# Performer linear attention with modulated layer norm and top-2 LoRA feed-forward

A Trainium2 kernel in Tile, and a series of changes to it. Each change is traced through the code, then its result is given.

The kernel walks over token blocks of 512, and for each block over eight steps, each covering two 128-token chunks of one group of four heads. In a step the TensorEngine computes scores in the `pa` banks, key sums in `ps` and outputs in `py`, while projections, layer norms, routing and the feed-forward of neighbouring blocks are interleaved by `run_full`, `amid` and `behind`. The running state `S[g]` carries the sums of earlier chunks, and the quotient of numerator and denominator is formed after a round trip through DRAM tiles. PSUM is shared through four `mm` slots, two `side` slots and the two `pa` banks, and SBUF tiles rotate through the slots of their tags. Tile's dependencies order readers and writers, and `keep_written_order` adds an edge that keeps each engine's instructions in the order in which the code writes them.

## The inputs

The reference program's inputs, by name, type and shape:

~~~text
L0_attn_x: float32 [2, 2048, 256]
L0_attn_W_attn: float32 [256, 768]
L0_attn_b_attn: float32 [768]
L0_attn_W_proj: float32 [256, 256]
L0_attn_b_proj: float32 [256]
L0_attn_omega: float32 [16, 128]
L0_ffn_Wg: float32 [4, 256]
L0_ffn_bg: float32 [4]
L0_ffn_Wi: float32 [1024, 256]
L0_ffn_Wo: float32 [256, 1024]
L0_ffn_A: float32 [4, 4, 256]
L0_ffn_B: float32 [4, 1024, 4]
L0_c: float32 [2, 256]
L0_wmod: float32 [256, 1536]
~~~

## The kernel

This version passes the check below.

~~~python
import math
from contextlib import ExitStack
import concourse.bass as bass
import concourse.tile as tile
from concourse import mybir
from concourse.masks import make_identity, make_lower_triangular, make_upper_triangular
from concourse._compat import with_exitstack
FP = mybir.dt.float32
AF = mybir.ActivationFunctionType
ALU = mybir.AluOpType
AX = mybir.AxisListType
P = 128
NH = 16
DH = 16
LN_EPS = 1e-5
DEN_EPS = 1e-6
def keep_written_order(tc):
    before = {}
    order = mybir.DependencyInfo(mybir.DependencyClass.NoSync, mybir.DependencyReason.DATA)
    for ins in list(tc.nc.cur_bb.bb.instructions):
        if ins.engine in before:
            tc.add_manual_dep(ins, before[ins.engine].name, order, reason="written order")
        before[ins.engine] = ins
@with_exitstack
def kernel_body(
    ctx: ExitStack,
    tc: tile.TileContext,
    x: bass.AP,
    w_attn: bass.AP,
    b_attn: bass.AP,
    w_proj: bass.AP,
    b_proj: bass.AP,
    omega: bass.AP,
    wgT: bass.AP,
    bg: bass.AP,
    wiT: bass.AP,
    woT: bass.AP,
    aT: bass.AP,
    bT: bass.AP,
    cT: bass.AP,
    wmod: bass.AP,
    out: bass.AP,
):
    nc = tc.nc
    B, T, C = x.shape
    KC = C // P
    M = omega.shape[1]
    E = wgT.shape[1]
    ER = aT.shape[1]
    R_ = ER // E
    F = wiT.shape[1]
    NF = F // P
    TB = 512
    NT = TB // P
    NBLK = T // TB
    NG = 4
    HG = NH // NG
    HW = 2 * DH
    VW = DH + 1
    CH = 8
    CG = P // 4
    W0, RHO = ER, ER + 1
    TH = TB // 2
    RG = 4
    assert M == P and KC == 2 and C == NH * DH and ER + 2 <= HW and RG * HW == P
    const = ctx.enter_context(tc.tile_pool(name="const", bufs=1))
    work = ctx.enter_context(tc.tile_pool(name="work", bufs=2))
    dram = ctx.enter_context(
        tc.tile_pool(name="dram", bufs=2, space=bass.MemoryType.DRAM)
    )
    psum = ctx.enter_context(tc.tile_pool(name="psum", bufs=4, space=bass.MemoryType.PSUM))
    def mm_tile(name):
        return psum.tile([P, TB], FP, tag="mm", name=name)
    def side_tile(name):
        return psum.tile([P, TB], FP, tag="side", name=name, bufs=2)
    N = B * NBLK
    st = {}
    def load(i, pieces=1):
        b, blk = divmod(i, NBLK)
        xt = work.tile([P, NT, C], FP, tag="xt", name=f"xt{i}", bufs=5)
        src = x[b, blk * TB : (blk + 1) * TB, :].rearrange("(t p) c -> p t c", p=P)
        n = NT // pieces
        for t in range(0, NT, n):
            nc.sync.dma_start(xt[:, t : t + n, :], src[:, t : t + n, :])
        st[i] = {"x": xt}
    w_sb = const.tile([P, KC, 3 * C], FP, name="w_sb")
    wi_sb = const.tile([P, KC, F], FP, name="wi_sb")
    wga_sb = const.tile([P, KC, E + ER], FP, name="wga_sb")
    bg_bc = const.tile([P, E], FP, name="bg_bc")
    bqk = const.tile([P, 4], FP, name="bqk")
    bv_bc = const.tile([P, C], FP, name="bv_bc")
    lb_sb = const.tile([P, F], FP, name="lb_sb")
    los = [const.tile([P, NT, RG, HW], FP, name=f"los{n}") for n in range(2)]
    om = const.tile([P, M], FP, name="om")
    wp_g = [const.tile([P, KC, C], FP, name=f"wp_g{b}") for b in range(B)]
    wo_g = [const.tile([P, NF, C], FP, name=f"wo_g{b}") for b in range(B)]
    bp_g = [const.tile([P, C], FP, name=f"bp_g{b}") for b in range(B)]
    modT = const.tile([P, 12, B], FP, name="modT")
    scale1 = const.tile([P, 2, KC, B], FP, name="scale1")
    ct_sb = const.tile([P, KC, B], FP, name="ct_sb")
    nc.sync.dma_start(ct_sb, cT.rearrange("(k p) b -> p k b", p=P))
    load(0, NT)
    wm = []
    for n in range(6):
        wm.append(work.tile([P, KC, C], FP, tag="g", name=f"wm{n}", bufs=NF))
    wmv = wmod.rearrange("(k p) n -> p k n", p=P)
    wav = w_attn.rearrange("(k p) n -> p k n", p=P)
    for n in (0, 1):
        nc.scalar.dma_start(wm[n], wmv[:, :, n * C : (n + 1) * C])
    cs = const.tile([P, KC, B], FP, name="cs")
    sig = const.tile([P, KC, B], FP, name="sig")
    nc.scalar.activation(sig, ct_sb, AF.Exp, scale=-1.0)
    nc.scalar.dma_start(bqk, b_attn[0 : 2 * C].rearrange("(c p) -> p c", p=P))
    for n in (1, 0):
        nc.scalar.dma_start(w_sb[:, :, n * C : (n + 1) * C], wav[:, :, n * C : (n + 1) * C])
    nc.vector.memset(om, -0.5)
    nc.vector.tensor_scalar_add(sig, sig, 1.0)
    nc.vector.reciprocal(sig, sig)
    nc.vector.tensor_mul(cs, ct_sb, sig)
    for j in range(HG):
        nc.sync.dma_start(om[2 * DH * j : 2 * DH * j + DH, :], omega)
    nc.sync.dma_start(w_sb[:, :, 2 * C : 3 * C], wav[:, :, 2 * C : 3 * C])
    nc.sync.dma_start(bv_bc, b_attn[2 * C : 3 * C].partition_broadcast(P))
    load(1)
    ident = const.tile([P, P], FP, name="ident")
    make_identity(nc, ident)
    lnm = const.tile([P, 1], FP, name="lnm")
    nc.vector.memset(lnm, -0.5 * math.log(M))
    mhalf = const.tile([P, NT], FP, name="mhalf")
    nc.vector.memset(mhalf, -0.5)
    def twice(ap):
        return ap.rearrange("p (j d) -> p j d", d=DH).unsqueeze(2).to_broadcast([P, HG, 2, DH])
    def halves(ap):
        return ap.rearrange("p (j s d) -> p j s d", s=2, d=DH)
    dup = work.tile([P, 2, P], FP, tag="rho", name="dup", bufs=1)
    for g in range(2):
        nc.gpsimd.tensor_copy(halves(dup[:, g, :]), twice(ident[:, g * P // 2 : (g + 1) * P // 2]))
    second_row = work.tile([P, P], FP, tag="kt", name="second_row")
    nc.vector.memset(halves(second_row[:])[:, :, 0, :], 0.0)
    nc.vector.memset(halves(second_row[:])[:, :, 1, :], 1.0)
    on_second = const.tile([P, 2], FP, name="on_second")
    nc.vector.tensor_mul(second_row, second_row, ident)
    nc.vector.tensor_reduce(on_second[:, 0:1], second_row, AX.X, ALU.add)
    nc.vector.tensor_scalar(on_second[:, 1:2], on_second[:, 0:1], -1.0, 1.0, ALU.mult, ALU.add)
    causal = [const.tile([P, P], FP, name=f"causal{n}") for n in range(2)]
    make_upper_triangular(nc, causal[0], val=1.0, diag=True)
    make_lower_triangular(nc, causal[1], val=1.0, diag=True)
    pa = [psum.tile([P, TB], FP, tag=f"pa{n}", name=f"pa{n}", bufs=1) for n in range(2)]
    spread = const.tile([2 * HW, P], FP, name="spread")
    tie = const.tile([P, E, E], FP, name="tie")
    csb = []
    def constants():
        for n in range(2):
            nc.vector.memset(pa[n], 0.0)
            nc.gpsimd.memset(los[n], 0.0)
        for b in range(B):
            csb.append(work.tile([P, KC, P], FP, tag="r", name=f"csb{b}"))
            nc.vector.tensor_copy(csb[b], cs[:, :, b : b + 1].to_broadcast([P, KC, P]))
        for n, w in ((0, W0), (1, RHO)):
            r0 = n * HW
            nc.vector.tensor_copy(
                spread[r0 : r0 + HW, :],
                ident[r0 : r0 + HW, r0 + w : r0 + w + 1].to_broadcast([HW, P]),
            )
        nc.vector.memset(tie, 0.0)
        for e in range(1, E):
            nc.vector.memset(tie[:, e, 0:e], 1.0)
    def load_more(s):
        if s == 0:
            for n in (3, 4, 2, 5):
                nc.sync.dma_start(wm[n], wmv[:, :, n * C : (n + 1) * C])
        elif s == 1:
            for b in range(B):
                nc.sync.dma_start(wp_g[b], w_proj.rearrange("(k p) n -> p k n", p=P))
                nc.sync.dma_start(bp_g[b], b_proj.partition_broadcast(P))
        elif s == 4:
            nc.sync.dma_start(wga_sb[:, :, 0:E], wgT.rearrange("(k p) n -> p k n", p=P))
            nc.sync.dma_start(wga_sb[:, :, E : E + ER], aT.rearrange("(k p) n -> p k n", p=P))
            nc.sync.dma_start(bg_bc, bg.partition_broadcast(P))
        elif s == 5:
            nc.sync.dma_start(wo_g[0], woT.rearrange("(k p) n -> p k n", p=P))
        elif s == 6:
            for j in range(RG):
                nc.sync.dma_start(lb_sb[HW * j : HW * j + ER, :], bT)
        elif s == 8:
            nc.sync.dma_start(wi_sb, wiT.rearrange("(k p) n -> p k n", p=P))
        elif s == 9:
            nc.sync.dma_start(wo_g[1], woT.rearrange("(k p) n -> p k n", p=P))
    def columns(which):
        pm = mm_tile(f"pm{which}")
        pmv = pm[:, 0 : 4 * B].rearrange("p (n b) -> p n b", b=B)
        for n in range(4):
            for k in range(KC):
                nc.tensor.matmul(
                    pmv[:, n, :],
                    wm[3 * which + n // 2][:, k, (n % 2) * P : (n % 2 + 1) * P],
                    cs[:, k, :],
                    start=(k == 0),
                    stop=(k == KC - 1),
                )
        nc.vector.tensor_copy(modT[:, 6 * which : 6 * which + 4, :], pmv)
        nc.vector.tensor_scalar_add(
            scale1[:, which], modT[:, 6 * which + 2 : 6 * which + 4, :], 1.0
        )
    def gate(b, gi):
        pg = mm_tile(f"pg{b}_{gi}")
        for k in range(KC):
            nc.tensor.matmul(
                pg[:, 0:C], csb[b][:, k, :], wm[2 + 3 * gi][:, k, :],
                start=(k == 0), stop=(k == KC - 1),
            )
        gt2 = work.tile([P, 2, C], FP, tag="rho", name=f"gate{b}_{gi}", bufs=1)
        sgn, row = gt2[:, 0, :], gt2[:, 1, :]
        nc.vector.tensor_scalar(sgn, pg[:, 0:C], 0.0, 2.0, ALU.is_ge, ALU.mult)
        nc.vector.tensor_scalar_add(sgn, sgn, -1.0)
        nc.vector.tensor_mul(row, pg[:, 0:C], sgn)
        nc.vector.scalar_tensor_tensor(row, row, 0.25, sgn, ALU.max, ALU.mult)
        if gi == 0:
            nc.vector.tensor_mul(
                wp_g[b], wp_g[b], row.unsqueeze(1).to_broadcast([P, KC, C])
            )
            nc.vector.tensor_mul(bp_g[b], bp_g[b], row)
        else:
            rows_g[b] = row
    rows_g = {}
    def gate_wo(b, f0, f1):
        for f in range(f0, f1, 2):
            nc.vector.tensor_mul(
                wo_g[b][:, f : f + 2, :], wo_g[b][:, f : f + 2, :],
                rows_g[b].unsqueeze(1).to_broadcast([P, 2, C]),
            )
    def ln_stats(src, nm):
        stats = work.tile([P, NT, 6], FP, tag="stats", name=f"stats{nm}")
        mv = work.tile([P, NT, 2], FP, tag="mv", name=f"mv{nm}")
        for t in range(NT):
            nc.vector.bn_stats(stats[:, t, :], src[:, t, :])
            nc.vector.bn_aggr(mv[:, t, :], stats[:, t, :])
        rstd = work.tile([P, NT], FP, tag="rstd", name=f"rstd{nm}")
        nc.vector.tensor_scalar_add(rstd, mv[:, :, 1], LN_EPS)
        nc.gpsimd.tensor_tensor(rstd, rstd, mhalf, ALU.pow)
        return mv, rstd
    def ln_apply(src, mv, rstd, nm):
        xh = work.tile([P, NT, C], FP, tag="xh", name=f"xh{nm}", bufs=1)
        for t in range(NT):
            nc.vector.tensor_scalar(
                xh[:, t, :], src[:, t, :], mv[:, t, 0:1], rstd[:, t : t + 1],
                ALU.subtract, ALU.mult,
            )
        return xh
    def to_channels(src, dst, b, which, nm):
        for k in range(KC):
            pt = (mm_tile if which else side_tile)(f"pt{nm}_{k}")
            for t in range(NT):
                nc.tensor.transpose(
                    pt[:, t * P : (t + 1) * P], src[:, t, k * P : (k + 1) * P], ident
                )
            parts = ((0, 1), (1, -1)) if which == 0 else ((None, 1),)
            for odd, step in parts:
                out, ins = (
                    ap if odd is None else
                    ap.rearrange("p (a o u) -> p a o u", o=2, u=P)[:, :, odd, :]
                    for ap in (dst[:, k, :], pt[:])
                )
                nc.vector.tensor_scalar(
                    out if step > 0 else out[:, :, ::-1], ins,
                    scale1[:, which, k, b : b + 1],
                    modT[:, 6 * which + k, b : b + 1],
                    ALU.mult, ALU.add,
                )
    def norm1_stats(i):
        st[i]["ln"] = ln_stats(st[i]["x"], f"a{i}")
    def norm1(i):
        s = st[i]
        s["xh"] = ln_apply(s["x"], *s["ln"], f"a{i}")
    def add_bias(i):
        s = st[i]
        nc.gpsimd.tensor_add(
            s["x"], s["x"], bp_g[i // NBLK][:].unsqueeze(1).to_broadcast([P, NT, C])
        )
    def channels1(i):
        s = st[i]
        s["hT"] = work.tile([P, KC, TB], FP, tag="hT", name=f"hT{i}", bufs=1)
        to_channels(s["xh"], s["hT"], i // NBLK, 0, f"a{i}")
        s["feat"], s["qd"] = {}, {}
    def query_key(i, n):
        s = st[i]
        pq = side_tile(f"pq{i}_{n}")
        for k in range(KC):
            nc.tensor.matmul(
                pq, w_sb[:, k, n * P : (n + 1) * P], s["hT"][:, k, :],
                start=(k == 0), stop=(k == KC - 1),
            )
        qs = work.tile([P, 2, TB], FP, tag="qs", name=f"qs{i}_{n}")
        nc.vector.tensor_scalar(
            qs[:, 0, :], pq, bqk[:, n : n + 1], 1.0 / math.sqrt(DH), ALU.add, ALU.mult
        )
        nc.scalar.activation(qs[:, 1, :], qs[:, 0, :], AF.Square)
        qd = dram.tile([2 * HG, 2, DH, TB], FP, tag="qd", name=f"qd{i}_{n}", bufs=4)
        nc.sync.dma_start(qd[:, 0], qs[:, 0, :])
        if i == 0:
            nc.scalar.dma_start(qd[:, 1], qs[:, 1, :])
        else:
            nc.sync.dma_start(qd[:, 1], qs[:, 1, :])
        s["qd"][n] = qd
    def bias_twice():
        pb = mm_tile("pb")
        for g in range(2):
            nc.tensor.matmul(pb[:, 4 * g : 4 * g + 4], dup[:, g, :], bqk, start=True, stop=True)
        st["bias"] = const.tile([P, 2, 4], FP, name="bias_twice")
        nc.vector.tensor_copy(st["bias"], pb[:, 0:8].rearrange("p (g n) -> p g n", n=4))
    def weights_twice(g, side, tag):
        wd = work.tile([P, KC, P], FP, tag=tag, name=f"wd{g}{side}", bufs=2 if tag == "y" else 1)
        c0 = side * C + g * P // 2
        for k in range(KC):
            nc.gpsimd.tensor_copy(halves(wd[:, k, :]), twice(w_sb[:, k, c0 : c0 + P // 2]))
        st["wd", g, side] = wd
    def features_at_once(g, side, tag):
        s = st[0]
        pq = mm_tile(f"pd{g}{side}")
        for k in range(KC):
            nc.tensor.matmul(
                pq, st["wd", g, side][:, k, :], s["hT"][:, k, :],
                start=(k == 0), stop=(k == KC - 1),
            )
        z = work.tile(
            [P, 2, TB], FP, tag=tag, name=f"z{g}{side}", bufs=2 if tag == "qs" else 1
        )
        nc.vector.tensor_scalar(
            z[:, 0, :], pq, st["bias"][:, g, 2 * side : 2 * side + 1], 1.0 / math.sqrt(DH),
            ALU.add, ALU.mult,
        )
        nc.scalar.activation(
            z[:, 1, :], z[:, 0, :], AF.Identity, scale=on_second[:, 0:1], bias=on_second[:, 1:2]
        )
        f = work.tile([P, TB], FP, tag=f"f{side}{g}", name=f"f0_{side}{g}", bufs=1)
        nc.vector.tensor_mul(f, z[:, 0, :], z[:, 1, :])
        s["feat"][side, g] = f
    def reload(i, n, hf):
        side, g = divmod(2 * n + hf, NG)
        f = work.tile([P, TB], FP, tag=f"f{side}{g}", name=f"f{i}_{side}{g}", bufs=1)
        nc.sync.dma_start(f, st[i]["qd"][n][hf * HG : (hf + 1) * HG].rearrange("j s d t -> (j s d) t"))
        st[i]["feat"][side, g] = f
    def values(i, t):
        s = st[i]
        if t == 0:
            s["v"] = work.tile([P, NT, NH, HW], FP, tag="v", name=f"v{i}")
            nc.gpsimd.memset(s["v"][:, :, :, DH:HW], 1.0)
        pv = side_tile(f"pv{i}_{t}")
        for k in range(KC):
            nc.tensor.matmul(
                pv[:, 0:C], s["hT"][:, k, t * P : (t + 1) * P], w_sb[:, k, 2 * C : 3 * C],
                start=(k == 0), stop=(k == KC - 1),
            )
        nc.vector.tensor_add(
            s["v"][:, t, :, 0:DH],
            pv[:, 0:C].rearrange("p (h d) -> p h d", d=DH),
            bv_bc[:].rearrange("p (h d) -> p h d", d=DH),
        )
    S, phi, turned, staged, y = {}, {}, {}, {}, {}
    def features(i, g, side):
        f = st[i]["feat"][side, g]
        pps = []
        for j in range(HG):
            pp = mm_tile(f"pp{i}_{g}{j}{side}")
            rs = slice(2 * DH * j, 2 * DH * (j + 1))
            nc.tensor.matmul(
                pp, om[rs, :], f[rs, :], start=True, stop=True, tile_position=(2 * DH * j, 0)
            )
            pps.append(pp)
        return i, g, side, pps
    def exponentials(i, g, side, pps):
        for j in range(HG):
            ph = work.tile(
                [P, TB], FP, tag=f"phi{side}", name=f"phi{i}_{g}{j}{side}", bufs=2 * HG
            )
            nc.scalar.activation(ph, pps[j], AF.Exp, bias=lnm)
            phi[i, g, side, j] = ph
    def carried(i, t):
        return (i % NBLK, t) != (NBLK - 1, NT - 1)
    def keys(i, g, t, tile):
        if not carried(i, t):
            return
        pk = tile(f"pk{i}_{g}{t}")
        for j in range(HG):
            nc.tensor.transpose(
                pk[:, j * P : (j + 1) * P], phi[i, g, 1, j][:, t * P : (t + 1) * P], ident
            )
        turned[i, g, t] = pk
    def keep_keys(i, g, t):
        if (i, g, t) in turned:
            kt = work.tile([P, HG, M], FP, tag="kt", name=f"kt{i}_{g}{t}")
            nc.scalar.copy(kt[:].rearrange("p h m -> p (h m)"), turned[i, g, t])
            turned[i, g, t] = kt
    def scores(*chunks):
        for j in range(HG):
            for i, g, t in sorted(chunks, key=lambda chunk: chunk[2] % 2):
                t0 = t * P
                for c in range(3, -1, -1) if t % 2 else range(4):
                    q0, q1 = (0, (c + 1) * CG) if t % 2 else (c * CG, P)
                    nc.tensor.matmul(
                        pa[t % 2][c * CG : (c + 1) * CG, j * P + q0 : j * P + q1],
                        phi[i, g, 1, j][:, t0 + c * CG : t0 + (c + 1) * CG],
                        phi[i, g, 0, j][:, t0 + q0 : t0 + q1],
                        start=True, stop=True,
                    )
    def mask(i, g, t):
        am = work.tile([P, HG, P], FP, tag="am", name=f"am{i}_{g}{t}")
        nc.vector.tensor_mul(
            am, pa[t % 2][:].rearrange("p (h q) -> p h q", h=HG),
            causal[t % 2][:].unsqueeze(1).to_broadcast([P, HG, P]),
        )
        staged[i, g, t] = am
    def outputs(i, g, ts):
        sums, ys = (side_tile(f"{nm}{i}_{g}{ts[0]}") for nm in ("ps", "py"))
        rows = [slice(j * HW, (j + 1) * HW) for j in range(HG)]
        cols = [slice(j * VW, (j + 1) * VW) for j in range(HG)]
        v = st[i]["v"]
        before, added = [], []
        for t in ts:
            s0 = (t % 2) * P
            ps, kt = sums[:, s0 : s0 + HG * VW], turned.pop((i, g, t), None)
            before.append(None if i % NBLK == 0 and t == 0 else S[g])
            if kt is None:
                continue
            for j in range(HG):
                for c in range(4):
                    cg = slice(c * CG, (c + 1) * CG)
                    nc.tensor.matmul(
                        ps[cg, cols[j]], kt[:, j, cg], v[:, t, g * HG + j, 0:VW],
                        start=True, stop=True,
                    )
            S[g] = work.tile([P, HG * VW], FP, tag=f"S{g}", name=f"S{i}_{g}{t}", bufs=3)
            added.append((S[g], ps, before[-1]))
        for new, ps, old in added:
            if old is None:
                nc.vector.tensor_copy(new, ps)
            else:
                nc.vector.tensor_add(new, ps, old)
        if ts[0] == 0:
            y[g] = work.tile([P, TB], FP, tag="y", name=f"y{i}_{g}")
        for t, state in zip(ts, before):
            tok = slice(t * P, (t + 1) * P)
            py, am = ys[:, (t % 2) * P : (t % 2 + 1) * P], staged.pop((i, g, t))
            for j in range(HG):
                nc.tensor.matmul(
                    py[rows[j], :], v[:, t, g * HG + j, :], am[:, j, :],
                    start=True, stop=state is None,
                )
            if state is not None:
                for j in range(HG):
                    nc.tensor.matmul(
                        py[j * HW : j * HW + VW, :], state[:, cols[j]], phi[i, g, 0, j][:, tok],
                        start=False, stop=True, tile_position=(0, j * HW),
                    )
        for t in ts:
            tok, py = slice(t * P, (t + 1) * P), ys[:, (t % 2) * P : (t % 2 + 1) * P]
            nc.scalar.copy(y[g][:, tok][:, ::-1] if t % 2 else y[g][:, tok], py)
        if ts[-1] == NT - 1:
            if g == 0:
                st[i]["ydr"] = dram.tile([NG, HG, 2, DH, TB], FP, tag="ydr", name=f"ydr{i}")
            nc.sync.dma_start(st[i]["ydr"][g].rearrange("j s d t -> (j s d) t"), y[g])
    def divide_load(i):
        s = st[i]
        den = work.tile([P, TB // CH], FP, tag="den", name=f"den{i}")
        nc.sync.dma_start(
            den, s["ydr"][:, :, 1, 0, :].rearrange("g j (c t) -> (g j) c t", c=CH)
        )
        num = work.tile([P, KC, TB], FP, tag="num", name=f"num{i}", bufs=1)
        for k in range(KC):
            nc.sync.dma_start(
                num[:, k, :],
                s["ydr"][2 * k : 2 * k + 2, :, 0].rearrange("g j d t -> (g j) d t"),
            )
        s["den"], s["yT"] = den, num
    def divide_invert(i):
        s = st[i]
        den = s["den"]
        nc.vector.tensor_scalar_add(den, den, DEN_EPS)
        nc.vector.reciprocal(den, den)
        rdr = dram.tile([NH, TB], FP, tag="rdr", name=f"rdr{i}")
        nc.sync.dma_start(rdr[:].rearrange("h (c t) -> (h c) t", c=CH), den)
        inv = work.tile([P, KC, TB], FP, tag="xh", name=f"inv{i}", bufs=1)
        for k in range(KC):
            nc.sync.dma_start(
                inv[:, k, :],
                rdr[k * 8 : (k + 1) * 8, :].unsqueeze(1).to_broadcast([8, DH, TB]),
            )
        s["inv"] = inv
    def divide(i):
        s = st[i]
        for k in range(KC):
            nc.vector.tensor_mul(s["yT"][:, k, :], s["yT"][:, k, :], s["inv"][:, k, :])
    def project(i, t0, t1):
        s = st[i]
        for t in range(t0, t1):
            po = side_tile(f"po{i}_{t}")
            for k in range(KC):
                nc.tensor.matmul(
                    po[:, 0:C], s["yT"][:, k, t * P : (t + 1) * P], wp_g[i // NBLK][:, k, :],
                    start=(k == 0), stop=(k == KC - 1),
                )
            nc.vector.tensor_add(s["x"][:, t, :], po[:, 0:C], s["x"][:, t, :])
    def norm2_stats(i):
        st[i]["ln"] = ln_stats(st[i]["x"], f"f{i}")
    def norm2(i):
        st[i]["xh"] = ln_apply(st[i]["x"], *st[i]["ln"], f"f{i}")
    def channels2(i):
        h2 = work.tile([P, KC, TB], FP, tag="h2", name=f"h2_{i}", bufs=1)
        to_channels(st[i]["xh"], h2, i // NBLK, 1, f"f{i}")
        st[i]["h2"] = h2
    def router(i):
        s = st[i]
        pr = side_tile(f"pr{i}")
        prv = pr[:, 0 : NT * (E + ER)].rearrange("p (t n) -> p t n", n=E + ER)
        for t in range(NT):
            for k in range(KC):
                for c in range(4):
                    t0 = t * P + c * CG
                    nc.tensor.matmul(
                        prv[c * CG : (c + 1) * CG, t, :],
                        s["h2"][:, k, t0 : t0 + CG], wga_sb[:, k, :],
                        start=(k == 0), stop=(k == KC - 1),
                    )
        lo = work.tile([P, NT, E, R_], FP, tag="lo", name=f"lo{i}")
        nc.vector.tensor_copy(
            lo[:].rearrange("p t e r -> p t (e r)"), prv[:, :, E : E + ER]
        )
        sc = work.tile([P, NT, E], FP, tag="sc", name=f"sc{i}")
        nc.vector.tensor_add(
            sc, prv[:, :, 0:E], bg_bc[:].unsqueeze(1).to_broadcast([P, NT, E])
        )
        red = work.tile([P, NT, 1], FP, tag="red", name=f"red{i}")
        nc.vector.tensor_reduce(red, sc, AX.X, ALU.max)
        nc.vector.tensor_tensor(sc, sc, red[:].to_broadcast([P, NT, E]), ALU.subtract)
        nc.scalar.activation(sc, sc, AF.Exp)
        s["lo"], s["sc"] = lo, sc
    def choose(i):
        s = st[i]
        lo, sc = s["lo"], s["sc"]
        tot = work.tile([P, NT, 1], FP, tag="tot", name=f"tot{i}")
        nc.vector.tensor_reduce(tot, sc, AX.X, ALU.add)
        nc.vector.reciprocal(tot, tot)
        nc.vector.tensor_mul(sc, sc, tot[:].to_broadcast([P, NT, E]))
        other = sc[:].unsqueeze(2).to_broadcast([P, NT, E, E])
        own = sc[:].unsqueeze(3).to_broadcast([P, NT, E, E])
        gt = work.tile([P, NT, E, E], FP, tag="gt", name=f"gt{i}")
        eq = work.tile([P, NT, E, E], FP, tag="eq", name=f"eq{i}")
        nc.vector.tensor_tensor(gt, other, own, ALU.is_gt)
        nc.vector.tensor_tensor(eq, other, own, ALU.is_equal)
        nc.vector.tensor_mul(eq, eq, tie[:].unsqueeze(1).to_broadcast([P, NT, E, E]))
        nc.vector.tensor_add(gt, gt, eq)
        rank = work.tile([P, NT, E], FP, tag="rank", name=f"rank{i}")
        nc.vector.tensor_reduce(rank, gt, AX.X, ALU.add)
        sel = work.tile([P, 2, NT, E], FP, tag="sel", name=f"sel{i}")
        for sl in range(2):
            nc.vector.scalar_tensor_tensor(
                sel[:, sl], rank, float(sl), sc, ALU.is_equal, ALU.mult
            )
        wt = work.tile([P, 2, NT, 1], FP, tag="wt", name=f"wt{i}")
        nc.vector.tensor_reduce(wt[:, :, :, 0], sel, AX.X, ALU.add)
        is2 = work.tile([P, NT, E], FP, tag="is2", name=f"is2{i}")
        nc.vector.tensor_scalar(is2, rank, 1.0, None, ALU.is_equal)
        nc.vector.tensor_mul(sel[:, 1], is2, wt[:, 0].to_broadcast([P, NT, E]))
        nc.vector.tensor_tensor(sel[:, 1], sel[:, 1], sel[:, 0], ALU.subtract)
        for n in range(2):
            nc.vector.tensor_mul(
                los[n][:, :, 0, 0:ER].rearrange("p t (e r) -> p t e r", r=R_),
                lo, sel[:, n].unsqueeze(3).to_broadcast([P, NT, E, R_]),
            )
        nc.vector.tensor_copy(los[0][:, :, 0, W0 : W0 + 1], wt[:, 0])
        inv = work.tile([P, NT, 1], FP, tag="iw", name=f"iw{i}")
        nc.vector.reciprocal(inv, wt[:, 0])
        nc.vector.tensor_mul(los[0][:, :, 0, RHO : RHO + 1], wt[:, 1], inv)
        for n in range(2):
            nc.vector.tensor_copy(
                los[n][:, :, 1:RG, 0 : RHO + 1],
                los[n][:, :, 0:1, 0 : RHO + 1].to_broadcast([P, NT, RG - 1, RHO + 1]),
            )
    def low_rank(i):
        s = st[i]
        s["lT"] = []
        for n in range(2):
            pl = mm_tile(f"pl{i}_{n}")
            for t in range(NT):
                nc.tensor.transpose(
                    pl[:, t * P : (t + 1) * P],
                    los[n][:, t].rearrange("p j r -> p (j r)"), ident,
                )
            lT = work.tile([P, TB], FP, tag=f"lT{n}", name=f"lT{i}_{n}", bufs=1)
            nc.scalar.copy(lT, pl)
            s["lT"].append(lT)
    def weigh(i):
        s = st[i]
        pw = []
        for n in range(2):
            pw.append(mm_tile(f"pw{i}_{n}"))
            rs = slice(HW * n, HW * (n + 1))
            nc.tensor.matmul(
                pw[n], spread[rs, :], s["lT"][0][rs, :],
                start=True, stop=True, tile_position=(HW * n, 0),
            )
        for k in range(KC):
            nc.vector.tensor_mul(s["h2"][:, k, :], s["h2"][:, k, :], pw[0])
        rho = work.tile([P, TB], FP, tag="rho", name=f"rho{i}", bufs=1)
        nc.scalar.copy(rho, pw[1])
        s["rho"], s["g"], s["unit"] = rho, {}, {}
    def low_step(s, n, banks, f0, ts):
        for j, ph in enumerate(banks):
            rs = slice(HW * j, HW * j + ER)
            nc.tensor.matmul(
                ph, lb_sb[rs, (f0 + j) * P : (f0 + j + 1) * P], s["lT"][n][rs, ts],
                start=False, stop=True, skip_group_check=True, tile_position=(HW * j, 0),
            )
    def hidden(i, u, banks=None):
        s = st[i]
        f0, t0 = RG * (u % 2), TH * (u // 2)
        ts = slice(t0, t0 + TH)
        banks = [b[:, 0:TH] for b in banks or [mm_tile(f"ph{i}_{u}{j}") for j in range(RG)]]
        for j, ph in enumerate(banks):
            f = f0 + j
            for k in range(KC):
                nc.tensor.matmul(
                    ph, wi_sb[:, k, f * P : (f + 1) * P], s["h2"][:, k, ts],
                    start=(k == 0), stop=False, skip_group_check=True,
                )
        s["unit"][u] = (banks, f0, ts)
    def first(i, u):
        s = st[i]
        banks, f0, ts = s["unit"][u]
        low_step(s, 0, banks, f0, ts)
        r = [
            work.tile([P, 2, TH], FP, tag="r", name=f"r{i}_{u}{n}") for n in range(2)
        ]
        for j, ph in enumerate(banks):
            nc.scalar.activation(r[j // 2][:, j % 2, :], ph, AF.Relu)
        s["unit"][u] = (banks, f0, ts, r)
    def second(i, u):
        s = st[i]
        banks, f0, ts, r = s["unit"].pop(u)
        low_step(s, 1, banks, f0, ts)
        for j, ph in enumerate(banks):
            f = f0 + j
            if f not in s["g"]:
                s["g"][f] = work.tile([P, TB], FP, tag="g", name=f"g{i}_{f}", bufs=NF)
            g = s["g"][f][:, ts]
            nc.vector.scalar_tensor_tensor(g, ph, 0.0, s["rho"][:, ts], ALU.max, ALU.mult)
            nc.gpsimd.tensor_add(g, g, r[j // 2][:, j % 2, :])
    def finish(i, t, tile=side_tile):
        s = st[i]
        po = tile(f"pf{i}_{t}")
        for f in range(NF):
            nc.tensor.matmul(
                po[:, 0:C], s["g"][f][:, t * P : (t + 1) * P], wo_g[i // NBLK][:, f, :],
                start=(f == 0), stop=(f == NF - 1),
            )
        nc.vector.tensor_add(s["x"][:, t, :], po[:, 0:C], s["x"][:, t, :])
    def store(i):
        b, blk = divmod(i, NBLK)
        nc.sync.dma_start(
            out[b, blk * TB : (blk + 1) * TB, :].rearrange("(t p) c -> p t c", p=P),
            st.pop(i)["x"],
        )
    def finish_last(i, t, f0, f1, banks={}):
        b, blk = divmod(i, NBLK)
        s = st[i]
        if f0 == 0:
            banks[t] = mm_tile(f"pf{i}_{t}")
        po = banks[t][:, 0:C]
        for f in range(f0, f1):
            nc.tensor.matmul(
                po, s["g"][f][:, t * P : (t + 1) * P], wo_g[b][:, f, :],
                start=(f == 0), stop=(f == NF - 1), skip_group_check=True,
            )
        if f1 == NF:
            nc.vector.tensor_add(s["x"][:, t, :], po, s["x"][:, t, :])
            r0 = blk * TB + t * P
            nc.sync.dma_start(out[b, r0 : r0 + P, :], s["x"][:, t, :])
    norm1_stats(0)
    columns(0)
    norm1(0)
    for g, side, tag in ((0, 1, "y"), (0, 0, "y"), (1, 1, "lT0"), (1, 0, "lT1")):
        weights_twice(g, side, tag)
    channels1(0)
    bias_twice()
    features_at_once(0, 1, "qs")
    features_at_once(0, 0, "qs")
    features_at_once(1, 1, "num")
    exponentials(*features(0, 0, 1))
    features_at_once(1, 0, "h2")
    constants()
    values(0, 0)
    exponentials(*features(0, 0, 0))
    query_key(0, 3)
    query_key(0, 1)
    for n, hf in ((3, 0), (1, 0), (3, 1), (1, 1)):
        reload(0, n, hf)
    values(0, 1)
    scores((0, 0, 0), (0, 0, 1))
    mask(0, 0, 0)
    mask(0, 0, 1)
    exponentials(*features(0, 1, 1))
    norm1_stats(1)
    PAIRS = NG * NT // 2
    def run_full(i, k, turn):
        a, p, q = i + 1, i - 1, i - 2
        late = a == N
        unit = None
        if (q >= 0 and k < 3) or (p >= 0 and k == 7):
            unit = (q, k + 1) if k < 3 else (p, 0)
        n = ({1: 2, 2: 0, 3: 3, 7: 1} if i == 0 else {0: 2, 1: 0, 2: 3, 7: 1}).get(k)
        if i == 0 and k == 0:
            values(0, 2)
            values(0, 3)
        if a < N and k == (i == 0):
            channels1(a)
        turned_here = (i, k) in ((0, 1), (1, 0), (1, 4))
        if turned_here:
            turn(mm_tile if k < 2 else side_tile)
        if p >= 0 and k == 3:
            project(p, 0, NT)
            norm2_stats(p)
        if q >= 0:
            t = ({4: 2, 5: 3} if late else {4: 0, 5: 1, 6: 2, 7: 3}).get(k)
            if t is not None:
                finish(q, t)
                if t == 3:
                    store(q)
        if p >= 0:
            if k == 4:
                channels2(p)
            elif k == 6 and q >= 0:
                low_rank(p)
        t = ({4: 0, 5: 1, 6: 2, 7: 3} if i == 0 else {0: 0, 1: 1, 2: 2, 7: 3}).get(k)
        if p >= 0 and k == 7:
            if q < 0:
                query_key(a, n)
                low_rank(p)
                values(a, t)
            weigh(p)
            if q < 0:
                turn(side_tile)
                turned_here, n, t = True, None, None
        if unit and k == 0:
            hidden(*unit)
        if a < N and n is not None:
            query_key(a, n)
        if unit and k:
            hidden(*unit)
        if unit:
            first(*unit)
        if late and k in (1, 2):
            finish(q, k - 1)
        if a < N and t is not None:
            values(a, t)
        if i == 0:
            if k in (4, 5):
                gate(k - 4, 0)
            elif k == 6:
                columns(1)
        elif i == 1 and k in (1, 4):
            gate(k // 4, 1)
        if not turned_here:
            turn(side_tile if unit else mm_tile)
        if unit:
            second(*unit)
    def amid(i, k):
        a, p = i + 1, i - 1
        if 0 <= p < N:
            if k == 0:
                divide_invert(p)
            elif k == 1:
                divide(p)
            elif k == 3:
                norm2(p)
        if a < N:
            for kk, n, hf in (
                (2, 2, 0), (2, 2, 1), (3, 0, 0), (3, 0, 1), (4, 3, 0), (4, 3, 1), (7, 1, 0), (7, 1, 1),
            ):
                if kk == k:
                    reload(a, n, hf)
        if i == 1:
            if 1 <= k <= 6:
                gate_wo((k - 1) // 3, *((0, 4), (4, 6), (6, 8))[(k - 1) % 3])
    def behind(i, k):
        a, p = i + 1, i - 1
        if 0 <= p < N and k == 5:
            choose(p)
        if i + 2 < N:
            if k == 1:
                load(i + 2)
            elif k == 5:
                norm1_stats(i + 2)
            elif k == 6:
                norm1(i + 2)
        if a < N and k == 6:
            if i == 0:
                add_bias(0)
            add_bias(a)
        if i < N and k == PAIRS - 1:
            divide_load(i)
    def chunk_at(n):
        i, n = divmod(n, NG * NT)
        return i, *divmod(n, NT)
    TOTAL = N * NG * NT
    for i in range(N):
        for k in range(PAIRS):
            n = (i * PAIRS + k) * 2
            g, t = k // 2, 2 * (k % 2)
            def turn(tile):
                for one in (t, t + 1):
                    keys(i, g, one, tile)
                for one in (t, t + 1):
                    keep_keys(i, g, one)
            run_full(i, k, turn)
            if k == 5 and i:
                router(i - 1)
            following = [chunk_at(m) for m in (n + 2, n + 3)] if n + 2 < TOTAL else []
            if following:
                scores(*following)
            outputs(i, g, (t, t + 1))
            gi, gg = divmod(n // NT + 1 + k % 2, NG)
            if gi < N:
                exponentials(*features(gi, gg, k % 2))
            for chunk in following:
                mask(*chunk)
            amid(i, k)
            if i == 0 and k == 0:
                norm1(1)
            if i == 0:
                load_more(2 * k)
                load_more(2 * k + 1)
            behind(i, k)
    p, q = N - 1, N - 2
    def other_set(name):
        return pa + [side_tile(f"{name}{n}") for n in range(2)]
    hidden(q, 1, other_set("last1"))
    first(q, 1)
    divide_invert(p)
    hidden(q, 2)
    second(q, 1)
    first(q, 2)
    hidden(q, 3, other_set("last3"))
    second(q, 2)
    first(q, 3)
    finish(q, 0, mm_tile)
    second(q, 3)
    divide(p)
    project(p, 0, NT)
    norm2_stats(p)
    norm2(p)
    finish(q, 1)
    channels2(p)
    finish(q, 2)
    router(p)
    choose(p)
    finish(q, 3)
    store(q)
    low_rank(p)
    weigh(p)
    hidden(p, 0)
    first(p, 0)
    hidden(p, 1, other_set("end1"))
    second(p, 0)
    first(p, 1)
    hidden(p, 2)
    second(p, 1)
    first(p, 2)
    hidden(p, 3, other_set("end3"))
    second(p, 2)
    first(p, 3)
    finish_last(p, 0, 0, NF)
    second(p, 3)
    finish_last(p, 1, 0, NF)
    for f0 in (0, RG):
        for t in (2, 3):
            finish_last(p, t, f0, f0 + RG)
    keep_written_order(tc)
def kernel(**inputs):
    import numpy as _np
    import concourse.bacc as _bacc
    import concourse.tile as _tile
    from concourse import mybir as _mybir
    from concourse.bass_utils import run_bass_kernel_spmd as _run
    a = {k: _np.asarray(v) for k, v in inputs.items()}
    lora_a, lora_b = a["L0_ffn_A"], a["L0_ffn_B"]
    laid = {
        "x": a["L0_attn_x"],
        "w_attn": a["L0_attn_W_attn"],
        "b_attn": a["L0_attn_b_attn"],
        "w_proj": a["L0_attn_W_proj"],
        "b_proj": a["L0_attn_b_proj"],
        "omega": a["L0_attn_omega"],
        "wgT": a["L0_ffn_Wg"].T,
        "bg": a["L0_ffn_bg"],
        "wiT": a["L0_ffn_Wi"].T,
        "woT": a["L0_ffn_Wo"].T,
        "aT": lora_a.reshape(-1, lora_a.shape[-1]).T,
        "bT": lora_b.transpose(0, 2, 1).reshape(-1, lora_b.shape[1]),
        "cT": a["L0_c"].T,
        "wmod": a["L0_wmod"],
    }
    nc = _bacc.Bacc("TRN2", target_bir_lowering=False, num_devices=1)
    arrays, args = {}, []
    for name, v in laid.items():
        v = _np.ascontiguousarray(v)
        arrays[f"in_{name}_dram"] = v
        args.append(
            nc.dram_tensor(
                f"in_{name}_dram", v.shape, _mybir.dt.from_np(v.dtype), kind="ExternalInput"
            ).ap()
        )
    shape = a["L0_attn_x"].shape
    args.append(
        nc.dram_tensor("out_0_dram", shape, _mybir.dt.float32, kind="ExternalOutput").ap()
    )
    with _tile.TileContext(nc) as tc:
        kernel_body(tc, *args)
    r = _run(nc, [arrays], core_ids=[0])
    return r.results[0]["out_0_dram"]
~~~

## The check

Each version is built for the chip and then run in the instruction-level simulator with its race detector on. The run must end, and the outputs must be finite and agree with the reference within bounds. A version can fail by a data race (a PSUM bank conflict among them), a semaphore race, a deadlock, NaN or inf, wrong values, a read of memory that it has not written, or a refusal by the build. The simulator fills memory that was never written with NaN and refuses most reads of bytes that still belong to an earlier tile. Tile gives a tile its slot at its first write; tiles of one tag take their slots in the order in which the code first writes them, while other ready work may be reordered; a deadlock over slots is found when the kernel is built.

## Change 1, to the kernel above

~~~diff
--- before.py
+++ after.py
@@ -343,8 +343,8 @@
     def values(i, t):
         s = st[i]
         if t == 0:
-            s["v"] = work.tile([P, NT, NH, HW], FP, tag="v", name=f"v{i}")
-            nc.gpsimd.memset(s["v"][:, :, :, DH:HW], 1.0)
+            s["v"] = work.tile([P, NT, NH, VW], FP, tag="v", name=f"v{i}")
+            nc.gpsimd.memset(s["v"][:, :, :, DH:VW], 1.0)
         pv = side_tile(f"pv{i}_{t}")
         for k in range(KC):
             nc.tensor.matmul(
~~~

The tile `v` is narrowed from `HW` to `VW` columns per head, and the memset that fills it with ones now covers the single column from `DH` to `VW`. Two things are to be checked: whether the matmul into `py[rows[j], :]` gets a stationary operand as wide as the rows it names, and whether every partition of `py` that `nc.scalar.copy` reads has been written.

`rows` still holds four slices of `HW` = 32 partitions, so `py[rows[j], :]` names 32 output partitions. Its stationary operand is `v[:, t, g * HG + j, :]`, whose last extent is now `VW = DH + 1` = 17. The Trainium skill's page "TensorE: Matmul & The Clock Gate" gives a matmul as `lhsT.T @ rhs`, so the stationary operand's columns become the output's partitions: 17 are offered for 32. In `outputs(0, 0, (0, 1))` the `ps` matmuls come first and take `0:VW`, 17 columns into a `cols[j]` of 17, so they agree. The next matmul written, for `t` = 0 and `j` = 0, is the `py` one, and its extents disagree.

`nc.scalar.copy` reads all 128 partitions of `py`. The matmul from `state` names only `j * HW : j * HW + VW`, so rows 17 to 31 of each head depend on the first matmul alone, and a `v` of 17 columns has nothing to put there. The copy is written after that matmul, so the build stops before reaching it.

Verdict: the build refuses it.

Result: the version was refused by the build.

~~~text
AssertionError: matmul output partition dimension mismatch: expected 17 (lhsT free dimension), but got 32
  line 917, in kernel: kernel_body(tc, *args)
  line 820, in kernel_body: outputs(i, g, (t, t + 1))
  line 445, in outputs: nc.tensor.matmul(
~~~

## Change 2, to the kernel above

~~~diff
--- before.py
+++ after.py
@@ -56,7 +56,6 @@
     NG = 4
     HG = NH // NG
     HW = 2 * DH
-    VW = DH + 1
     CH = 8
     CG = P // 4
     W0, RHO = ER, ER + 1
@@ -413,12 +412,10 @@
     def outputs(i, g, ts):
         sums, ys = (side_tile(f"{nm}{i}_{g}{ts[0]}") for nm in ("ps", "py"))
         rows = [slice(j * HW, (j + 1) * HW) for j in range(HG)]
-        cols = [slice(j * VW, (j + 1) * VW) for j in range(HG)]
         v = st[i]["v"]
         before, added = [], []
         for t in ts:
-            s0 = (t % 2) * P
-            ps, kt = sums[:, s0 : s0 + HG * VW], turned.pop((i, g, t), None)
+            ps, kt = sums[:, (t % 2) * P : (t % 2 + 1) * P], turned.pop((i, g, t), None)
             before.append(None if i % NBLK == 0 and t == 0 else S[g])
             if kt is None:
                 continue
@@ -426,10 +423,10 @@
                 for c in range(4):
                     cg = slice(c * CG, (c + 1) * CG)
                     nc.tensor.matmul(
-                        ps[cg, cols[j]], kt[:, j, cg], v[:, t, g * HG + j, 0:VW],
+                        ps[cg, rows[j]], kt[:, j, cg], v[:, t, g * HG + j, :],
                         start=True, stop=True,
                     )
-            S[g] = work.tile([P, HG * VW], FP, tag=f"S{g}", name=f"S{i}_{g}{t}", bufs=3)
+            S[g] = work.tile([P, P], FP, tag=f"S{g}", name=f"S{i}_{g}{t}", bufs=3)
             added.append((S[g], ps, before[-1]))
         for new, ps, old in added:
             if old is None:
@@ -449,8 +446,8 @@
             if state is not None:
                 for j in range(HG):
                     nc.tensor.matmul(
-                        py[j * HW : j * HW + VW, :], state[:, cols[j]], phi[i, g, 0, j][:, tok],
-                        start=False, stop=True, tile_position=(0, j * HW),
+                        py[rows[j], :], state[:, rows[j]], phi[i, g, 0, j][:, tok],
+                        start=False, stop=True,
                     )
         for t in ts:
             tok, py = slice(t * P, (t + 1) * P), ys[:, (t % 2) * P : (t % 2 + 1) * P]
@@ -713,7 +710,7 @@
             values(0, 3)
         if a < N and k == (i == 0):
             channels1(a)
-        turned_here = (i, k) in ((0, 1), (1, 0), (1, 4))
+        turned_here = (i, k) in ((0, 1), (1, 0), (1, 4), (1, 6))
         if turned_here:
             turn(mm_tile if k < 2 else side_tile)
         if p >= 0 and k == 3:
@@ -728,18 +725,14 @@
         if p >= 0:
             if k == 4:
                 channels2(p)
-            elif k == 6 and q >= 0:
+            elif k == (6 if q >= 0 else 7):
                 low_rank(p)
-        t = ({4: 0, 5: 1, 6: 2, 7: 3} if i == 0 else {0: 0, 1: 1, 2: 2, 7: 3}).get(k)
+        if p >= 0 and q < 0 and k == 7:
+            turn(side_tile)
+            query_key(a, n)
+            turned_here, n = True, None
         if p >= 0 and k == 7:
-            if q < 0:
-                query_key(a, n)
-                low_rank(p)
-                values(a, t)
             weigh(p)
-            if q < 0:
-                turn(side_tile)
-                turned_here, n, t = True, None, None
         if unit and k == 0:
             hidden(*unit)
         if a < N and n is not None:
@@ -750,6 +743,7 @@
             first(*unit)
         if late and k in (1, 2):
             finish(q, k - 1)
+        t = ({4: 0, 5: 1, 6: 2, 7: 3} if i == 0 else {0: 0, 1: 1, 2: 2, 7: 3}).get(k)
         if a < N and t is not None:
             values(a, t)
         if i == 0:
~~~

The running state `S` is widened to `HW` columns per head, and `turn`, `low_rank`, `query_key` and `values` are reordered in `run_full`. Two things are to be checked: whether every column of `state[:, rows[j]]` is written before `py` accumulates from it, and whether each `side` and `mm` slot taken around `(1, 6)` and `(1, 7)` is released by work written before its next owner.

For each `t` with a `kt` the loops run `j` over four slices `rows[j]` of 32 columns and `c` over four slices `cg` of 32 partitions, so 16 matmuls write all 128 by 128 elements of `ps`. Columns 16 to 31 of each head in `v` are ones from the memset. `tensor_copy` or `tensor_add` then fills the whole `[P, P]` tile `S[g]`. Each `state[:, rows[j]]` is 32 written columns for the 32 partitions that the `am` matmul has just started with `start=True`.

`side` has two slots. At `(1, 6)` its owners are two `pk`, then `ps` and `py`; at `(1, 7)` up to two `pk`, `pq`, `pv`, `ps`, `py`. The reader of each is written before the owner two places later. `mm` has four slots: at `(1, 7)` two `pl` are copied to `lT`, two `pw` are read in `weigh`, and `hidden(0, 0)` then takes all four until `second(0, 0)`. Between those calls stand `first` and `values(2, 3)`, and only `side` is taken. `turned_here` keeps `turn` to one call, so the written order satisfies every wait.

Verdict: it passes the check.

Result: the version passed the check.

## Change 3, to the kernel above

~~~diff
--- before.py
+++ after.py
@@ -56,7 +56,6 @@
     NG = 4
     HG = NH // NG
     HW = 2 * DH
-    VW = DH + 1
     CH = 8
     CG = P // 4
     W0, RHO = ER, ER + 1
@@ -413,12 +412,10 @@
     def outputs(i, g, ts):
         sums, ys = (side_tile(f"{nm}{i}_{g}{ts[0]}") for nm in ("ps", "py"))
         rows = [slice(j * HW, (j + 1) * HW) for j in range(HG)]
-        cols = [slice(j * VW, (j + 1) * VW) for j in range(HG)]
         v = st[i]["v"]
         before, added = [], []
         for t in ts:
-            s0 = (t % 2) * P
-            ps, kt = sums[:, s0 : s0 + HG * VW], turned.pop((i, g, t), None)
+            ps, kt = sums[:, (t % 2) * P : (t % 2 + 1) * P], turned.pop((i, g, t), None)
             before.append(None if i % NBLK == 0 and t == 0 else S[g])
             if kt is None:
                 continue
@@ -426,10 +423,10 @@
                 for c in range(4):
                     cg = slice(c * CG, (c + 1) * CG)
                     nc.tensor.matmul(
-                        ps[cg, cols[j]], kt[:, j, cg], v[:, t, g * HG + j, 0:VW],
+                        ps[cg, rows[j]], kt[:, j, cg], v[:, t, g * HG + j, :],
                         start=True, stop=True,
                     )
-            S[g] = work.tile([P, HG * VW], FP, tag=f"S{g}", name=f"S{i}_{g}{t}", bufs=3)
+            S[g] = work.tile([P, P], FP, tag=f"S{g}", name=f"S{i}_{g}{t}", bufs=3)
             added.append((S[g], ps, before[-1]))
         for new, ps, old in added:
             if old is None:
@@ -449,8 +446,8 @@
             if state is not None:
                 for j in range(HG):
                     nc.tensor.matmul(
-                        py[j * HW : j * HW + VW, :], state[:, cols[j]], phi[i, g, 0, j][:, tok],
-                        start=False, stop=True, tile_position=(0, j * HW),
+                        py[rows[j], :], state[:, rows[j]], phi[i, g, 0, j][:, tok],
+                        start=False, stop=True,
                     )
         for t in ts:
             tok, py = slice(t * P, (t + 1) * P), ys[:, (t % 2) * P : (t % 2 + 1) * P]
@@ -700,6 +697,7 @@
     mask(0, 0, 1)
     exponentials(*features(0, 1, 1))
     norm1_stats(1)
+    norm1(1)
     PAIRS = NG * NT // 2
     def run_full(i, k, turn):
         a, p, q = i + 1, i - 1, i - 2
~~~

The running state `S` is widened to `HW` columns per head, and a call of `norm1(1)` is added before the main loop, the one inside the loop staying. Two things are to be checked: whether the one `xh` slot passes safely between the two `norm1(1)` calls and on to `channels1(1)`, and whether every column of `state[:, rows[j]]` is written before `py` accumulates from it.

`ln_apply` takes tag `xh` with `bufs=1`. The first `norm1(1)` is written after `channels1(0)`, whose transposes are the last readers of the tile of block 0, so the slot can pass on. The tile it fills has no reader. Its only accesses are four VectorE writes, and the second `norm1(1)`, at the end of step `(0, 0)`, takes the slot after them. No other `xh` owner stands between: `inv` first appears in `amid(1, 0)`. The `x`, `mv` and `rstd` of block 1 are unchanged, since `add_bias(1)` comes at step 6 and `norm1_stats(2)` at step 5. `channels1(1)` at `(0, 1)` reads the second tile, which `st[1]["xh"]` now names.

For each `t` with a `kt`, 16 matmuls cover four `rows[j]` of 32 columns by four `cg` of 32 partitions, all of the 128 by 128 `ps`, and `tensor_copy` or `tensor_add` fills all of `S[g]`. `state[:, rows[j]]` thus has 32 written columns, as many as `py[rows[j], :]` has partitions, and the `am` matmul with `start=True` has written those partitions first.

Verdict: it passes the check.

Result: the version passed the check.

## Change 4, on top of change 3

~~~diff
--- before.py
+++ after.py
@@ -748,17 +748,15 @@
             first(*unit)
         if late and k in (1, 2):
             finish(q, k - 1)
-        if a < N and t is not None:
-            values(a, t)
         if i == 0:
             if k in (4, 5):
                 gate(k - 4, 0)
             elif k == 6:
                 columns(1)
-        elif i == 1 and k in (1, 4):
-            gate(k // 4, 1)
-        if not turned_here:
-            turn(side_tile if unit else mm_tile)
+        t = ({4: 0, 5: 1, 6: 2, 7: 3} if i == 0 else {0: 0, 1: 1, 2: 2, 7: 3}).get(k)
+        if a < N and t is not None:
+            values(a, t)
+        turn(side_tile if unit else mm_tile)
         if unit:
             second(*unit)
     def amid(i, k):
@@ -779,6 +777,8 @@
         if i == 1:
             if 1 <= k <= 6:
                 gate_wo((k - 1) // 3, *((0, 4), (4, 6), (6, 8))[(k - 1) % 3])
+            if k in (0, 3):
+                gate(k // 3, 1)
     def behind(i, k):
         a, p = i + 1, i - 1
         if 0 <= p < N and k == 5:
@@ -822,8 +822,6 @@
             for chunk in following:
                 mask(*chunk)
             amid(i, k)
-            if i == 0 and k == 0:
-                norm1(1)
             if i == 0:
                 load_more(2 * k)
                 load_more(2 * k + 1)
~~~

The second `norm1(1)` call goes, `gate(b, 1)` moves into `amid`, `t` is recomputed before a later `values`, and the closing `turn` becomes unconditional. Two things are to be checked: whether steps that already ran `turn` or `values` can repeat them with `kt`, `v` and PSUM slots staying correct, and whether each `gate` row in `rho` outlives its `gate_wo` reads.

`turn` runs twice at `(0, 1)`, `(1, 0)`, `(1, 4)` and `(1, 7)`. The second run transposes the same `phi[i, g, 1, j]` into new `pk` tiles, and `turned[i, g, t]` ends as a new `kt`. The first pair of `kt` has no access beyond its copies, so its two slots come free, and `outputs` pops the second pair with equal contents. At `(1, 7)` `hidden(0, 0)` holds all four `mm` slots, but `unit` is set and the repeat takes `side_tile`; at the other steps `unit` is `None` and no `mm` tile is held. `values(2, 3)` repeats there too: with `t` = 3 it allocates no `v`, and VectorE writes the same numbers before block 2 reads them.

`rho` has one slot. `gate(0, 1)` stands in `amid(1, 0)`, and its reads in `amid` at steps 1 to 3. `gate(1, 1)` follows the `gate_wo` lines of step 3, its reads are at steps 4 to 6, and `weigh(0)` comes in `run_full(1, 7)`. Every last read precedes the next owner. The remaining `norm1(1)` still precedes `channels1(1)`.

Verdict: it passes the check.

Result: the version passed the check.
